# A change to a kernel

A Trainium2 kernel in raw Bass. Each change is traced through the code before it is run; then its result is given, and at the end why.

## The inputs

From the reference program:

~~~python
kernel_name = 'mk_macaron_d1_jaxref_r4_709d52'
~~~

The reference program's inputs, by name, type and shape:

~~~text
L0_attn_hidden_states: float32 [1, 2048, 512]
L0_attn_Wq: float32 [512, 768]
L0_attn_Wk: float32 [512, 768]
L0_attn_Wv: float32 [512, 768]
L0_attn_Wa: float32 [512, 6]
L0_attn_Wb: float32 [512, 6]
L0_attn_Wg: float32 [512, 768]
L0_attn_Wo: float32 [768, 512]
L0_attn_conv_q: float32 [768, 4]
L0_attn_conv_k: float32 [768, 4]
L0_attn_conv_v: float32 [768, 4]
L0_attn_rms_w: float32 [128]
L0_ffn_gate_w: float32 [8, 512]
L0_ffn_gate_b: float32 [8]
L0_ffn_bias: float32 [8]
L0_ffn_w1: float32 [8, 352, 512]
L0_ffn_b1: float32 [8, 352]
L0_ffn_w2: float32 [8, 512, 352]
L0_ffn_b2: float32 [8, 512]
~~~

## The kernel

This version passes the check below. Parts that the changes do not touch are left out, as marked.

~~~python
from contextlib import ExitStack
import numpy as np
import concourse.bass as bass
from concourse import mybir
F32, F16, I32 = mybir.dt.float32, mybir.dt.float16, mybir.dt.int32
ACT = mybir.ActivationFunctionType
ALU = mybir.AluOpType
AX = mybir.AxisListType.X
P = 128
T, D = 2048, 512
E, HID = 8, 352
NT = T // P
KD = D // P
KH = 3
LAST = HID - 2 * P
SLOT_TILES = (2 * T + E * (P - 1)) // P
FW = KD * HID + KH * D
HEADS = 6
PAIRS = HEADS // 2
KINDS = 6
TAPS = 4
CH = 512
NCH = T // CH
TPC = CH // P
HALO = TAPS - 1
NCOL = PAIRS * KINDS * P
NAB = 2 * HEADS
BLOCK = 1024
PIECES = (KD * NCOL + 2 * PAIRS * D) // BLOCK
OWN = 2
PIECE = BLOCK + NAB
STAGES = 3
WSCALE = 256.0
UNSCALE = 1.0 / WSCALE
EPS = 1e-5
MAGIC = 12582912.0
RSQRT_SEED = float(0x5F3759DF)
PI2 = float(2 * np.pi)
LAST_BANKS = (6, 3, 4, 7)
UNITS = PAIRS * NCH
HI_PAD = SLOT_TILES + 1
GSCALE = 2048.0
BEHIND = 4
PEELED = 4
PAIR = 2 * P
NPAIR = NT // 2
BYPE = 2
AHEAD = 8
CUTS = [(at, min(CH, FW - at)) for at in range(0, FW, CH)]
HALVES = ((0, 3 * CH), (3 * CH, FW))
LATER = OWN + BYPE
LOW_BANKS = (6, 7, 0, 1)
FIRST_BANKS = {2: 5, 3: 3}
BY_PE = (2, 5, 8, 11, 14)
BY_DVE = tuple(n for n in range(NT) if n not in BY_PE)
HEAD_START = 4
OUT_ORDER = (0, 1, 2, 3, 4, 6, 5, 7, 9, 8, 10, 12, 11, 13, 15, 14)
SUM_BANKS = (3, 0, 1, 5, 2)
class Chain:
    def __init__(self, eng, sem):
        self.eng, self.sem, self.base, self.n = eng, sem, 0, 0
    def __call__(self, ins):
        self.n += 1
        ins.then_inc(self.sem, 1)
        return self.n
    def wait(self, token=None):
        self.eng.wait_ge(self.sem, self.base + (self.n if token is None else token))
    def loop(self, lo, hi, per, body):
        start, self.n = self.base + self.n, 0
        with self.eng.Fori(lo, hi) as i:
            self.base = start + (i - lo) * per
            body(i)
            assert self.n == per, (self.n, per)
        self.base, self.n = start + (hi - lo) * per, 0
def build(nc, x_in, ffn_w, gate_wT, gate_bias, b1, att_w, conv, rms_w, turns, out):
    ctx = ExitStack()
    with ctx:
        def sb(name, shape, dt=F32):
            return ctx.enter_context(nc.sbuf_tensor(name, shape, dt))
        def sem(name):
            return ctx.enter_context(nc.semaphore(name))
        def dram(name, shape, dt=F32):
            return nc.dram_tensor(name, shape, dt).ap()
# ... lines 84 to 87 left out
        ident = sb("ident", [P, P])
# ... lines 89 to 122 left out
        ATT = PIECES * PIECE
        ARENA = 38700
# ... lines 125 to 127 left out
            def __init__(self, at=0):
                self.at = at
            def __call__(self, shape, dt=F32, rows=P):
                n = int(np.prod(shape))
                words = n if dt != F16 else (n + 1) // 2
                v = space[0:rows, ATT + self.at:ATT + self.at + words]
                self.at += words
                assert self.at <= ARENA, self.at
                if dt != F32:
                    v = v.bitcast(dt)
                if len(shape) > 1:
                    names = " ".join("abcd"[:len(shape)])
                    v = v.rearrange(f"p ({names}) -> p {names}", **dict(zip("abcd", shape)))
                return v
        WEND = E * FW - ATT
# ... lines 143 to 147 left out
        xg = lay([2, D])
        xh, xl = lay([2, D], F16), lay([2, D], F16)
# ... lines 150 to 169 left out
        S, S2, KEY, QP = (lay([NT, E]) for _ in range(4))
# ... lines 171 to 174 left out
        SCL = lay([2, NT])
# ... lines 176 to 228 left out
        bank = [ctx.enter_context(nc.psum_tensor(f"bank{i}", [P, 512], F32)) for i in range(8)]
        def w1(ph, part, k, ev):
            return wflat[ph][:, bass.ds(ev * (2 * FW) + (part * FW + k * HID), HID)]
        def w2(ph, part, c, ev):
            return wflat[ph][:, bass.ds(ev * (2 * FW) + (part * FW + KD * HID + c * D), D)]
        def w_proj(part, k, col):
            at = k * NCOL + col
            return att[:, at // BLOCK, part, at % BLOCK:at % BLOCK + P]
        def w_ab(part, k):
            return att[:, k, part, BLOCK:PIECE]
        def w_out(part, r):
            at = KD * NCOL + r * D
            return att[:, at // BLOCK, part, at % BLOCK:at % BLOCK + D]
        consts = sem("consts")
        params = sem("params")
# ... lines 244 to 246 left out
        w_in = [sem(f"w_in{i}") for i in range(STAGES)]
        w_hi = sem("w_hi")
        w_ready = sem("w_ready")
        w_diff = sem("w_diff")
        w_low = sem("w_low")
        w_save = sem("w_save")
        w_back = [sem(f"w_back{e}") for e in range(E)]
        a_in = sem("a_in")
        a_hi, a_lo = sem("a_hi"), sem("a_lo")
        g_in = [sem(f"g_in{i}") for i in range(NCH)]
        s_rstd = sem("s_rstd")
        s_xn = sem("s_xn")
        g_out = [sem(f"g_out{i}") for i in range(NCH)]
        s_xt = sem("s_xt")
        s_xtc = sem("s_xtc")
        s_gw, s_gwc = sem("s_gw"), sem("s_gwc")
        s_raw, s_rawc = sem("s_raw"), sem("s_rawc")
        s_gate = sem("s_gate")
        s_onehot = sem("s_onehot")
        s_dm = sem("s_dm")
        s_tanh = sem("s_tanh")
        s_count = sem("s_count")
        s_rank = sem("s_rank")
        s_tiles = sem("s_tiles")
        s_ohs = sem("s_ohs")
        s_inv = sem("s_inv")
        s_route = sem("s_route")
        xg_in = [sem("xg_in0"), sem("xg_in1")]
        m_xt, m_z, m_ht, m_y = (sem(n) for n in ("m_xt", "m_z", "m_ht", "m_y"))
        m_xh, m_h, m_hh = (sem(n) for n in ("m_xh", "m_h", "m_hh"))
        m_xl, m_zb, m_hl, m_yo = (sem(n) for n in ("m_xl", "m_zb", "m_hl", "m_yo"))
        s_gates = sem("s_gates")
        s_slotg = sem("s_slotg")
        y_st = [sem("y_st0"), sem("y_st1")]
        dve = sem("dve")
        pool = sem("pool")
        actc = sem("actc")
        cg_in = sem("cg_in")
        c_rstd, c_xn, c_xt, c_xh, c_xl = (sem(n) for n in ("c_rstd", "c_xn", "c_xt", "c_xh", "c_xl"))
        c_ab, c_th, c_sig, c_sgh, c_sgl = (sem(n) for n in ("c_ab", "c_th", "c_sig", "c_sgh", "c_sgl"))
        c_proj, c_ev, c_frac, c_trig, c_conv = (sem(n) for n in ("c_proj", "c_ev", "c_frac", "c_trig", "c_conv"))
        c_bc, c_scan, c_sq, c_sqa, c_ssq = (sem(n) for n in ("c_bc", "c_scan", "c_sq", "c_sqa", "c_ssq"))
        c_ms, c_pow, c_rb, c_root = (sem(n) for n in ("c_ms", "c_pow", "c_rb", "c_root"))
        c_norm, c_out, c_ob, c_x2 = (sem(n) for n in ("c_norm", "c_out", "c_ob", "c_x2"))
        c_xs, c_var, c_pvar = (sem(n) for n in ("c_xs", "c_var", "c_pvar"))
        c_gated, c_oh = (sem(n) for n in ("c_gated", "c_oh"))
        x2_st = [sem("x2_st0"), sem("x2_st1")]
        x1_st = sem("x1_st")
        cy_in = [sem("cy_in0"), sem("cy_in1")]
# ... lines 296 to 307 left out
        def landed(g, times):
            return 16 * (times - 1 if g == 0 else times)
        def rows4(ap, g):
            return ap[bass.ds(g * CH, CH), :].rearrange("(a p) d -> p a d", p=P)
        @block.sync
        def _(sp):
            def fetch_group(ph, g):
                sp.dma_start(lg[ph][:, g], rows4(x_rows if ph else x_in, g)).then_inc(g_in[g], 16)
            def fetch_first(i):
                sp.dma_start(lg[0][:, 0, i], x_in[i * P:(i + 1) * P, :]).then_inc(x_first[i], 16)
            def weights_in(e):
                if OWN <= e - STAGES < LATER:
                    sp.wait_ge(w_low, len(CUTS) * (e - STAGES - OWN + 1))
                elif e >= STAGES:
                    sp.wait_ge(w_ready, e - STAGES + 1 - (BYPE if e - STAGES >= LATER else 0))
                if e == LATER + 2:
                    sp.wait_ge(m_xt, 3)
                sp.dma_start(wstage[:, e % STAGES], ffn_w[e, :, :]).then_inc(w_in[e % STAGES], 16)
            def store_group(ph, g):
                sp.wait_ge(s_xn, NT * ph + TPC * (g + 1))
                sp.dma_start(rows4(xn_rows, g), lg[ph][:, g]).then_inc(g_out[g], 16)
            def slot_weights():
                def turn(j, keep=False):
                    if keep:
                        sp.dma_start(w_saved[bass.ds(j, 1), :, :].rearrange("a p w -> p (a w)"),
                                     wexp[:, bass.ds(j, 1), :].rearrange("p a w -> p (a w)")).then_inc(w_save, 16)
                    sp.wait_ge(a_lo, j + 1)
                    sp.dma_start(apiece, att_w[bass.ds(j, 1), :, :].rearrange("a p w -> p (a w)")).then_inc(a_in, 16)
                sp.wait_ge(s_slotg, 1)
                sp.wait_ge(w_ready, E - BYPE)
                sp.wait_ge(w_low, len(CUTS) * BYPE)
                with sp.Fori(0, E) as j:
# ... lines 340 to 342 left out
            def tiles_landed(k, n):
                marks = [sp.value_load(ready[0:1, par, k, n:n + 1], min_val=16, max_val=32 * SLOT_TILES) for par in (0, 1)]
                return lambda: [sp.wait_ge(y_st[par], marks[par]) for par in (0, 1)]
            def slots_scattered(ph):
                for par in (0, 1):
                    sp.wait_ge(y_st[par], 16 * (ph + 1) * (SLOT_TILES // 2 + 1 - par))
# ... lines 349 to 369 left out
            def group_in(c):
                sp.dma_start(group_rows[c], rows4(x_in, c)).then_inc(cg_in, 16)
            def group_out(c):
                if c == 0:
                    sp.wait_ge(c_half, 3)
                    sp.wait_ge(c_sum, 2)
                else:
                    sp.wait_ge(cy_in[1], 16 * c)
                sp.dma_start(rows4(x_rows, c), group_rows[c]).then_inc(x1_st, 16)
            def next_group_in(c):
                if c > 1:
                    sp.wait_ge(x1_st, 16 * c)
                    sp.wait_ge(c_xn, TPC * c)
                group_in(c)
            def x2_summed(chunks):
                for par in (0, 1):
                    sp.wait_ge(x2_st[par], 16 * (TPC // 2) * chunks)
            def expert_back(e):
                sp.dma_start(wexp2[:, e], w_saved[e, :, :]).then_inc(w_back[e], 16)
            sp.wait_ge(w_save, 16 * E)
            group_in(0)
# ... lines 391 to 424 left out
            for e in (6, 7):
                sp.wait_ge(m_xt, SLOT_TILES + e - 2)
                expert_back(e)
            sp.wait_ge(m_xt, SLOT_TILES + E + 2)
            for g in range(NCH - 1):
                sp.wait_ge(g_out[g], 16 * 2)
# ... lines 431 to 433 left out
            def outputs_in(k, q):
                last_ready[k][q]()
                sp.dma_start(y_last[:, k, 2 * q:2 * q + 2],
                             y_rows[k * T + q * PAIR:k * T + (q + 1) * PAIR, :].rearrange("(a p) d -> p a d", p=P)).then_inc(yl_in[k][q], 16)
            def sum_out(n):
                if n in BY_PE:
                    sp.wait_ge(f_act, BY_PE.index(n) + 1)
                else:
                    sp.wait_ge(f_sum, BY_DVE.index(n) + 1)
                sp.dma_start(out[bass.ds(n * P, P), :], rows_last[n // TPC][:, n % TPC]).then_inc(f_out, 16)
# ... lines 444 to 451 left out
        def _(gp):
            ch = Chain(gp, pool)
            def seq(ins):
                ch(ins)
                ch.wait()
            def select(out_, in_, op, fill, base, pattern, per_row):
                seq(gp.affine_select(out=out_, in_=in_, compare_op=op, fill=fill, base=base, pattern=pattern,
                                     channel_multiplier=per_row))
            def count(out_, base, pattern, per_row):
                return gp.iota(out_, pattern=pattern, base=base, channel_multiplier=per_row,
                               allow_small_or_imprecise_dtypes=True)
# ... lines 463 to 478 left out
            def more_constants():
                sel_rows = sel[:, :, :, :].rearrange("r t p (h c) -> r (t p h) c", h=2)
                for first in (0, 32):
                    select(sel_rows, sel_rows, ALU.not_equal, 1.0, -first, [[-1, NAB], [0, 64]], 1)
                seq(gp.memset(unscale[:, :], 0.0))
                seq(gp.affine_select(out=unscale[:, :], in_=unscale[:, :], compare_op=ALU.not_equal, fill=-UNSCALE, base=0,
                                     pattern=[[-1, P]], channel_multiplier=1))
                seq(gp.memset(minus[:, :], 0.0))
                gp.affine_select(out=minus[:, :], in_=minus[:, :], compare_op=ALU.not_equal, fill=-1.0, base=0,
                                 pattern=[[-1, P]], channel_multiplier=1).then_inc(consts, 1)
                gp.wait_ge(consts, 3)
            def gather(dst, rows, index, done):
                gp.indirect_dma_start(dst, None, rows, bass.IndirectOffsetOnAxis(ap=index, axis=0)).then_inc(done, 16)
            def scatter(ph, t):
                gp.wait_ge(m_yo, SLOT_TILES * ph + t + 3)
                gp.indirect_dma_start(y_rows, bass.IndirectOffsetOnAxis(ap=slot_dst[:, t:t + 1], axis=0),
                                      yo[:, t % 2], None).then_inc(y_st[t % 2], 16)
            def add_outputs(c, k):
                gp.wait_ge(cy_in[0] if k else cg_in, 16 * (c + 1 - k))
                gp.dma_start(xgrp, y_rows[bass.ds(k * T + c * CH, CH), :].rearrange("(a p) d -> p a d", p=P),
                             accum_op=ALU.add).then_inc(cy_in[k], 16)
            def slots(ph):
                for g in range(NCH):
                    gp.wait_ge(g_out[g], 16 * (ph + 1))
                gp.wait_ge(s_route, ph + 1)
                for t in range(SLOT_TILES + BEHIND):
                    if t < SLOT_TILES:
                        if t >= 2:
                            gp.wait_ge(m_xt, SLOT_TILES * ph + t + 1)
                        gather(xg[:, t % 2], xn_rows, slot_src[:, t:t + 1], xg_in[t % 2])
                    if t >= BEHIND:
                        scatter(ph, t - BEHIND)
            def root_of(u):
                gp.wait_ge(c_ms, u + 1)
                gp.tensor_tensor(root_, msq, power[:, :, :], ALU.pow).then_inc(c_pow, 1)
            def std_of(n, par, lo=0, hi=TPC):
                gp.wait_ge(c_var, n + 1)
                gp.tensor_tensor(rstd[:, par, 0, lo:hi], nt4[:, 0, lo:hi], power[:, lo:hi, 0], ALU.pow).then_inc(c_pvar, 1)
            def add_out(c, i):
                n = TPC * c + i
                gp.wait_ge(c_ob, n + 1)
                gp.wait_ge(x1_st, 16 * (c + 1))
                gp.dma_start(x_rows[n * P:(n + 1) * P, :], ob[:, n % 2], accum_op=ALU.add).then_inc(x2_st[n % 2], 16)
# ... lines 522 to 549 left out
        def _(pe):
            def transpose4(dst, src):
                for k in range(KD):
                    last = pe.transpose(dst[:, k * P:(k + 1) * P], src[:, k * P:(k + 1) * P], ident[:, :])
                return last
            def products(dst, terms):
                for n, (a, b) in enumerate(terms):
                    last = pe.matmul(dst, a, b, start=(n == 0), stop=(n == len(terms) - 1))
                return last
            def pair_in(ph, q):
                o = NT * ph
                for n in (2 * q, 2 * q + 1):
# ... lines 562 to 568 left out
                    pe.wait_ge(s_xtc, o + n + 1)
                    rows = x2_tail[:, i] if ph and g == NCH - 1 else lg[ph][:, g, i]
                    transpose4(bank[n % 2], rows).then_inc(s_xt, 1)
            def score(ph, q):
                pe.wait_ge(s_xtc, NT * ph + 2 * q + 4)
                if NPAIR * ph + q:
                    pe.wait_ge(s_rawc, NPAIR * ph + q)
                products(bank[2][0:E, P:P + PAIR],
                         [(gw[:, k, :], xgT[ph][:, q % 2, k, :]) for k in range(KD)]).then_inc(s_raw, 1)
            def score_back(ph, q):
                pe.wait_ge(s_rawc, NPAIR * ph + q + 1)
                for i in (0, 1):
                    n = 2 * q + i
                    last = pe.transpose(bank[2][:, n * E:(n + 1) * E], raws[ph][:, i * P:(i + 1) * P], ident[0:E, 0:E])
                last.then_inc(s_gate, 1)
            def low_piece(e, i):
                n = len(CUTS) * (e - OWN) + i
                at, w = CUTS[i]
                b = LOW_BANKS[n % (4 if n < AHEAD else 2)]
                pe.wait_ge(w_hi, e - OWN + 1)
                if n >= 4:
                    pe.wait_ge(w_low, n - (3 if n < AHEAD else 1))
                pe.matmul(bank[b][:, 0:w], ident[:, :], wstage[:, e % STAGES, at:at + w], start=True, stop=False, skip_group_check=True)
                pe.matmul(bank[b][:, 0:w], unscale[:, :], wexp[:, e, at:at + w], start=False, stop=True,
                          skip_group_check=True).then_inc(w_diff, 1)
            def route(ph):
# ... lines 595 to 600 left out
                    for n in range(AHEAD):
                        low_piece(OWN + n // len(CUTS), n % len(CUTS))
                for k in (0, 1):
                    if k and not ph:
                        for n in range(AHEAD, AHEAD + 2):
                            low_piece(OWN + n // len(CUTS), n % len(CUTS))
                    pe.wait_ge(s_ohs, 2 * ph + k + 1)
                    for t in range(NT):
                        last = pe.matmul(bank[5][:, 0:SLOT_TILES], OHlo[ph][:, k, t, :], OHtok[ph][:, k, t, 0:SLOT_TILES],
                                         start=k + t == 0, stop=k == 1 and t == NT - 1)
                last.then_inc(s_inv, 1)
            def slot_gates(ph, k):
                pe.wait_ge(s_gates, 2 * ph + k + 1)
                for n in range(2 * NT):
                    last = pe.matmul(bank[5][:, KH * P:KH * P + SLOT_TILES], OHlo[ph][:, k, n % NT, :],
                                     OHgate[ph][:, k, n, 0:SLOT_TILES], start=k + n == 0, stop=k == 1 and n == 2 * NT - 1)
                if k:
                    last.then_inc(s_slotg, 1)
            def slots(ph):
                o = SLOT_TILES * ph
                g = (SLOT_TILES // 2 + 1) * ph
                def xt(t, j, par):
                    pe.wait_ge(xg_in[par], 16 * (g - par * ph + j + 1))
                    transpose4(bank[par], xg[:, par]).then_inc(m_xt, 1)
                def expert(t):
                    return pe.value_load(tile_exp[0:1, bass.ds(t, 1)], min_val=0, max_val=E - 1)
                def up(t, par, ev):
                    if isinstance(t, int) and t < E:
                        if ph:
                            pe.wait_ge(w_back[t], 16)
                        elif OWN <= t < OWN + BYPE:
                            pe.wait_ge(w_low, len(CUTS) * (t - OWN + 1))
                        else:
                            pe.wait_ge(w_ready, t + 1 if t < OWN else t + 1 - BYPE)
                    pe.wait_ge(m_xl, o + t + 3)
                    products(bank[2 + par][:, 0:HID],
                             [(a[:, par, k * P:(k + 1) * P], w1(ph, part, k, ev))
                              for k in range(KD) for a, part in ((xh, 0), (xh, 1), (xl, 0))]).then_inc(m_z, 1)
                def ht(t, par):
                    pe.wait_ge(m_h, o + t + 3)
                    for c in range(KH):
                        last = pe.transpose(bank[4 + par][:, c * P:(c + 1) * P], hact[:, par, c * P:(c + 1) * P], ident[:, :])
                    last.then_inc(m_ht, 1)
                def down(t, par, ev):
                    pe.wait_ge(m_hl, o + t + 3)
                    pe.wait_ge(m_yo, o + t + 1)
                    products(bank[6 + par][:, :],
                             [(a[:, par, c, :], w2(ph, part, c, ev)) for c in range(KH)
                              for a, part in ((hh, 0), (hh, 1), (hl, 0))]).then_inc(m_y, 1)
                if not ph:
                    for n in range(AHEAD + 2, BYPE * len(CUTS)):
                        low_piece(OWN + n // len(CUTS), n % len(CUTS))
                pe.wait_ge(s_route, ph + 1)
                slot_gates(ph, 0)
                xt(0, 0, 0)
                slot_gates(ph, 1)
                pe.wait_ge(s_tiles, ph + 1)
                pe.wait_ge(m_xl, o + 2)
                up(0, 0, expert(0))
                xt(1, 0, 1)
                def step(t, j, par, this, after):
                    other = 1 - par
                    ht(t, par)
                    up(t + 1, other, after)
                    if this is None:
                        this = expert(t)
                    xt(t + 2, j + 1, par)
                    down(t, par, this)
                def two_steps(j):
                    after = expert(2 * j + 1)
                    step(2 * j, j, 0, None, after)
                    then = expert(2 * j + 2)
                    step(2 * j + 1, j, 1, after, then)
                for j in range(PEELED):
                    two_steps(j)
                with pe.Fori(PEELED, SLOT_TILES // 2 - 1) as j:
                    two_steps(j)
                t = SLOT_TILES - 3
                this, after, then = expert(t), expert(t + 1), expert(t + 2)
                step(t, t // 2, 0, this, after)
                ht(t + 1, 1)
                up(t + 2, 0, then)
                down(t + 1, 1, after)
                ht(t + 2, 0)
                if ph:
# ... lines 686 to 689 left out
            def first_part(i, k):
                if k == "x":
                    pe.wait_ge(cg_in, 16)
                    if i == 2:
                        pe.wait_ge(c_half, 1)
                    rows = group_rows[0][:, i]
                else:
                    pe.wait_ge(yf_in[k], 16)
                    rows = y_first[:, k, i]
                last = pe.matmul(bank[FIRST_BANKS[i]][:, :], ident[:, :], rows, start=k == "x", stop=k == 1)
                if k == 1:
                    last.then_inc(c_first, 1)
            def first_rest():
                first_part(2, "x")
                first_part(2, 1)
                first_part(3, 0)
                first_part(3, 1)
# ... lines 707 to 719 left out
            def last_sums():
                for m in range(len(BY_PE)):
                    if m:
                        last_part(m, "x")
                    last_part(m, 0)
                    last_part(m, 1)
            def transpose_tile(c, i):
                pe.wait_ge(c_xn, TPC * c + i + 1)
                if i == 3:
                    pe.wait_ge(c_xl, TPC * c + 1)
                elif c:
                    pe.wait_ge(c_ev, KINDS * (PAIRS * c - 1) + 4 + i)
                for k in range(KD):
                    last = pe.matmul(bank[i % 3][:, k * P:(k + 1) * P], xnt[:, i % 2, k * P:(k + 1) * P], ident[:, :],
                                     start=k == 0, stop=k == KD - 1, is_transpose=True)
                last.then_inc(c_xt, 1)
            def leave_low(c, i):
                pe.wait_ge(c_xh, TPC * c + i + 1)
                pe.matmul(bank[i % 3][:, :].rearrange("p (k c) -> p k c", k=KD), minus[:, :],
                          xT[c % 2][:, 0, :, i * P:(i + 1) * P], start=False, stop=True,
                          skip_group_check=True).then_inc(c_xs, 1)
            def terms(c, weights):
                x = xT[c % 2]
                return [(weights(part, k), x[:, half, k, :]) for k in range(KD) for part, half in ((0, 0), (1, 0), (0, 1))]
            def logits(c):
                pe.wait_ge(c_xl, TPC * (c + 1))
                products(bank[2][0:NAB, :], terms(c, w_ab)).then_inc(c_ab, 1)
            def project(u, kind):
                c, p = divmod(u, PAIRS)
                m = KINDS * u + kind
                if p == 0 and kind == 0:
                    pe.wait_ge(c_xl, TPC * (c + 1))
                if p == 0 and kind == 2:
                    pe.wait_ge(c_th, c + 1)
                if m >= 3:
                    pe.wait_ge(c_ev, m - 2)
                col = (p * KINDS + kind) * P
                products(bank[m % 3][:, :], terms(c, lambda part, k: w_proj(part, k, col))).then_inc(c_proj, 1)
            def spread(u):
                c, p = divmod(u, PAIRS)
                pe.wait_ge(c_sgl, c + 1)
                if u:
                    pe.wait_ge(c_scan, u)
                products(bank[3][:, :], [(sel[:, 1, p, :], sigab)])
                products(bank[4][:, :], [(sel[:, 0, p, :], sigab)]).then_inc(c_bc, 1)
            def mean_square(u):
                pe.wait_ge(c_sqa, u + 1)
                for i in range(TPC):
                    last = products(bank[5][:, 2 * i:2 * i + 2], [(sqa[:, i * P:(i + 1) * P], heads)])
                last.then_inc(c_ssq, 1)
            def spread_roots(u):
                pe.wait_ge(c_rb, u + 1)
                for i in range(TPC):
                    last = pe.transpose(bank[5][:, i * P:(i + 1) * P], rootb[:, i].rearrange("p h c -> p (h c)"), ident[:, :])
                last.then_inc(c_root, 1)
            def project_out(c, i):
                n = TPC * c + i
                pe.wait_ge(c_norm, PAIRS * (c + 1))
                if n >= 2:
                    pe.wait_ge(c_ob, n - 1)
                products(bank[6 + i % 2][:, :],
                         [(a[:, r, i * P:(i + 1) * P], w_out(part, r))
                          for r in range(2 * PAIRS) for a, part in ((oh[c % 2], 0), (oh[c % 2], 1), (ol[c % 2], 0))]).then_inc(c_out, 1)
            def project_last(c, units, start, stop):
                for i in range(TPC):
                    todo = [(a[:, r, i * P:(i + 1) * P], w_out(w, r)) for r in units
                            for a, w in ((oh[c % 2], 0), (oh[c % 2], 1), (ol[c % 2], 0))]
                    for n, (a, b) in enumerate(todo):
                        last = pe.matmul(bank[LAST_BANKS[i]][:, :], a, b, start=start and n == 0, stop=stop and n == len(todo) - 1)
                    if stop:
                        last.then_inc(c_out, 1)
# ... lines 791 to 889 left out
            pe.wait_ge(gw_in, 16)
            products(bank[4][:, 0:E], [(ones[:, :], gw[:, k, :]) for k in range(KD)]).then_inc(s_gw, 1)
            for q in range(NPAIR + 2):
                if q < NPAIR:
# ... lines 894 to 912 left out
        def _(act):
            ch = Chain(act, actc)
            def split_high(e):
                act.wait_ge(w_in[e % STAGES], 16 * (e // STAGES + 1))
                act.activation(wexp[:, e, 0:FW], wstage[:, e % STAGES], ACT.Copy, scale=WSCALE).then_inc(w_hi, 1)
            def low_piece(e, i):
                n = len(CUTS) * (e - OWN) + i
                at, w = CUTS[i]
                b = LOW_BANKS[n % (4 if n < AHEAD else 2)]
                act.wait_ge(w_diff, n + 1)
                act.activation(wexp[:, e, FW + at:FW + at + w], bank[b][:, 0:w], ACT.Copy, scale=WSCALE).then_inc(w_low, 1)
            def half_high(e, h):
                lo, hi = HALVES[h]
                act.wait_ge(w_in[e % STAGES], 16 * (e // STAGES + 1))
                act.activation(wexp[:, e, lo:hi], wstage[:, e % STAGES, lo:hi], ACT.Copy, scale=WSCALE).then_inc(w_hi, 1)
            def normalise_row(ph, n):
                g, i = divmod(n, TPC)
                act.wait_ge(s_rstd, NCH * ph + g + 1)
                act.wait_ge(s_xt, NT * ph + n + 1)
                rows = x2_tail[:, i] if ph and g == NCH - 1 else lg[ph][:, g, i]
                act.activation(lg[ph][:, g, i], rows, ACT.Identity, scale=rstd[:, g, 0, i:i + 1],
                               bias=rstd[:, g, 1, i:i + 1]).then_inc(s_xn, 1)
            def copy_pair(ph, q):
                if NPAIR * ph + q >= 2:
                    act.wait_ge(s_raw, NPAIR * ph + q - 1)
                for i in (0, 1):
                    n = 2 * q + i
                    act.wait_ge(s_xt, NT * ph + n + 1)
                    act.activation(xgT[ph][:, q % 2, :, i * P:(i + 1) * P],
                                   bank[n % 2][:, :].rearrange("p (k c) -> p k c", k=KD), ACT.Copy).then_inc(s_xtc, 1)
            def copy_raws(ph, q):
                act.wait_ge(s_raw, NPAIR * ph + q + 1)
                if NPAIR * ph + q:
                    act.wait_ge(s_gate, NPAIR * ph + q)
                act.activation(raws[ph], bank[2][0:E, P:P + PAIR], ACT.Copy).then_inc(s_rawc, 1)
            def slots(ph):
                o = SLOT_TILES * ph
                def x_high(t, par):
                    act.wait_ge(m_xt, o + t + 3)
                    act.wait_ge(m_z, o + t + 1)
                    act.activation(xh[:, par], bank[par][:, :], ACT.Copy).then_inc(m_xh, 1)
                def silu(t, par):
                    act.wait_ge(m_zb, o + t + 3)
                    act.wait_ge(m_ht, o + t + 1)
                    act.activation(hact[:, par, 0:HID], z[:, par], ACT.Silu).then_inc(m_h, 1)
                def h_high(t, par):
                    act.wait_ge(m_ht, o + t + 3)
                    act.wait_ge(m_y, o + t + 1)
                    act.activation(hh[:, par].rearrange("p a b -> p (a b)"), bank[4 + par][:, 0:KH * P], ACT.Copy).then_inc(m_hh, 1)
                def piece(q):
                    act.wait_ge(a_in, 16 * (q + 1))
                    act.activation(att[:, bass.ds(q, 1), 0, :].rearrange("p a w -> p (a w)"), apiece, ACT.Copy, scale=WSCALE).then_inc(a_hi, 1)
                def step(t, par):
                    h_high(t, par)
                    x_high(t + 2, par)
                    silu(t + 1, 1 - par)
                x_high(0, 0)
                silu(0, 0)
                x_high(1, 1)
                for t in range(2 * PEELED):
                    step(t, t % 2)
                    if not ph:
                        for e, h in {0: ((5, 0),), 1: ((5, 1), (6, 0)), 2: ((6, 1),), 3: ((7, 0),), 4: ((7, 1),)}.get(t, ()):
                            half_high(e, h)
                split = PEELED if ph else PEELED + PIECES
                if not ph:
                    act.wait_ge(w_ready, E - BYPE)
                    act.wait_ge(w_low, len(CUTS) * BYPE)
                    with act.Fori(PEELED, split) as j:
                        step(2 * j, 0)
                        step(2 * j + 1, 1)
                        piece(j - PEELED)
                with act.Fori(split, SLOT_TILES // 2 - 1) as j:
                    step(2 * j, 0)
                    step(2 * j + 1, 1)
                t = SLOT_TILES - 3
                step(t, 0)
                h_high(t + 1, 1)
                silu(t + 2, 0)
                h_high(t + 2, 0)
            def normalise(c, i):
                act.wait_ge(c_rstd, c + 2 if c else 1 + i // 2)
                if TPC * c + i >= 2:
                    act.wait_ge(c_xt, TPC * c + i - 1)
                rows = group_rows[c][:, i] if c or i < 2 else bank[FIRST_BANKS[i]][:, :]
                act.activation(xnt[:, i % 2], rows, ACT.Identity, scale=rstd[:, 0, 0, i:i + 1],
                               bias=rstd[:, 0, 1, i:i + 1]).then_inc(c_xn, 1)
            def first_rows(i):
                act.activation(group_rows[0][:, i], bank[FIRST_BANKS[i]][:, :], ACT.Copy).then_inc(c_sum, 1)
            def last_rows(m):
                n = BY_PE[m]
                act.wait_ge(f_pe, m + 1)
                act.activation(rows_last[n // TPC][:, n % TPC], bank[SUM_BANKS[m]][:, :], ACT.Copy).then_inc(f_act, 1)
            def x_high(c, i):
                act.wait_ge(c_xt, TPC * c + i + 1)
                act.activation(xT[c % 2][:, 0, :, i * P:(i + 1) * P], bank[i % 3][:, :].rearrange("p (k c) -> p k c", k=KD),
                               ACT.Copy).then_inc(c_xh, 1)
            def x_low(c, i):
                act.wait_ge(c_xs, TPC * (c - 1) + i + 1)
                act.activation(xT[c % 2][:, 1, :, i * P:(i + 1) * P], bank[i % 3][:, :].rearrange("p (k c) -> p k c", k=KD),
                               ACT.Copy).then_inc(c_xl, 1)
            def sigmoids(c):
                act.wait_ge(c_ab, c + 1)
                act.activation(abt[0:NAB], bank[2][0:NAB, :], ACT.Tanh, scale=0.5 * UNSCALE).then_inc(c_th, 1)
                act.wait_ge(c_th, c + 1)
                ch(act.activation(abs_[0:NAB], abt[0:NAB], ACT.Copy, scale=0.5, bias=0.5))
                ch.wait()
                if c:
                    act.wait_ge(c_bc, PAIRS * c)
                act.activation(sigab[0:NAB], abs_[0:NAB], ACT.Copy).then_inc(c_sgh, 1)
            def evacuate(u, kind):
                c, p = divmod(u, PAIRS)
# ... lines 1025 to 1041 left out
            def trig(u):
                act.wait_ge(c_frac, u + 1)
                if u:
                    act.wait_ge(c_scan, u)
                act.activation(spin[:, 0], ang[:, u % 2], ACT.Sin, scale=PI2)
                ch(act.activation(turned, ang[:, u % 2], ACT.Abs))
                ch.wait()
                act.activation(spin[:, 1], turned, ACT.Sin, scale=-PI2, bias=half_pi[:, 0:1]).then_inc(c_trig, 1)
            def squares(u):
                act.wait_ge(c_scan, u + 1)
                act.activation(sqs, res[:, u % PAIRS], ACT.Square).then_inc(c_sq, 1)
            def mean_squares(u):
                act.wait_ge(c_ssq, u + 1)
                act.activation(msq.rearrange("p a b -> p (a b)"), bank[5][:, 0:2 * TPC], ACT.Identity,
                               bias=epsc[:, 0:1]).then_inc(c_ms, 1)
            def repeat_roots(u):
                act.wait_ge(c_pow, u + 1)
                if u:
                    act.wait_ge(c_root, u)
                act.activation(rootb, root_.unsqueeze(3).to_broadcast([P, TPC, 2, P // 2]), ACT.Copy).then_inc(c_rb, 1)
            def gate_high(u):
                c, p = divmod(u, PAIRS)
                act.wait_ge(c_gated, u + 1)
                if c >= 2:
                    act.wait_ge(c_out, TPC * (c - 1))
                if u == PAIRS:
                    act.wait_ge(x1_st, 16)
                act.activation(oh[c % 2][:, 2 * p:2 * p + 2], on, ACT.Copy).then_inc(c_oh, 1)
            def out_tile(c, i):
                n = TPC * c + i
                act.wait_ge(c_out, n + 1)
                if n >= 2:
                    act.wait_ge(x2_st[n % 2], 16 * (n // 2))
                act.activation(ob[:, n % 2], bank[6 + i % 2][:, :], ACT.Copy, scale=UNSCALE).then_inc(c_ob, 1)
            def attention():
                normalise(0, 0)
# ... lines 1078 to 1213 left out
        def _(v):
            ch = Chain(v, dve)
            def seq(ins):
                ch(ins)
                ch.wait()
            def stats(rows):
                for i in range(TPC):
                    ch(v.bn_stats(bst[:, i], rows[:, i]))
                ch.wait()
            def split_low(e):
                v.wait_ge(w_in[e % STAGES], 16 * (e // STAGES + 1))
                seq(v.tensor_scalar(wexp[:, e, 0:FW], wstage[:, e % STAGES], WSCALE, None, ALU.mult))
                v.scalar_tensor_tensor(wexp[:, e, FW:2 * FW], wstage[:, e % STAGES], WSCALE, wexp[:, e, 0:FW],
                                       ALU.mult, ALU.subtract).then_inc(w_ready, 1)
            def low_cut(e, i):
                at, w = CUTS[i]
                v.wait_ge(w_hi, BYPE + 1 + (0 if e == LATER else 2 * (e - LATER) - (1 if at < HALVES[1][0] else 0)))
                last = v.scalar_tensor_tensor(wexp[:, e, FW + at:FW + at + w], wstage[:, e % STAGES, at:at + w], WSCALE,
                                              wexp[:, e, at:at + w], ALU.mult, ALU.subtract)
                if i == len(CUTS) - 1:
                    last.then_inc(w_ready, 1)
            def round_down(dst, src, tmp_):
                seq(v.tensor_scalar(tmp_, src, -63.5, 1.0 / P, ALU.add, ALU.mult))
                seq(v.tensor_scalar(dst, tmp_, MAGIC, MAGIC, ALU.add, ALU.subtract))
            def route(ph):
                def bc(x):
                    return x.unsqueeze(2).to_broadcast([P, NT, E])
# ... lines 1241 to 1252 left out
                seq(v.reduce_max(k1, S2, AX))
                v.tensor_tensor(dm, k1, m1, ALU.subtract).then_inc(s_dm, 1)
                seq(v.tensor_tensor(KEY, S2, bc(k1), ALU.is_equal))
                seq(v.tensor_tensor(KEY, KEY, desc[:, :, :], ALU.mult))
# ... lines 1257 to 1319 left out
            def marks(ph):
                seq(v.tensor_scalar(posf, SCL, 63.5, 1.0 / P, ALU.add, ALU.mult))
                seq(v.tensor_scalar(posf, posf, MAGIC, MAGIC, ALU.add, ALU.subtract))
                seq(v.tensor_tensor(posf, posf, st8[:, E - 2:E].unsqueeze(2).to_broadcast([P, 2, NT]), ALU.add))
                seq(v.tensor_scalar(hi_f, posf, 0.5, -0.25, ALU.mult, ALU.add))
                seq(v.tensor_scalar(hi_f, hi_f, MAGIC, MAGIC, ALU.add, ALU.subtract))
                seq(v.tensor_tensor(posf, posf, hi_f, ALU.subtract))
                v.tensor_scalar(ready[:, 1], hi_f, 16.0, 16.0 * (SLOT_TILES // 2) * ph, ALU.mult, ALU.add)
                v.tensor_scalar(ready[:, 0], posf, 16.0, 16.0 * (SLOT_TILES // 2 + 1) * ph, ALU.mult, ALU.add).then_inc(s_ready, 1)
            def slots(ph):
                o = SLOT_TILES * ph
                def x_low(t, par):
                    v.wait_ge(m_xh, o + t + 1)
                    v.tensor_tensor(xl[:, par], bank[par][:, :], xh[:, par], ALU.subtract).then_inc(m_xl, 1)
                def add_bias(t, par):
                    ev = v.value_load(tile_exp[0:1, bass.ds(t, 1)], min_val=0, max_val=E - 1)
                    v.wait_ge(m_z, o + t + 3)
                    v.wait_ge(m_h, o + t + 1)
                    v.scalar_tensor_tensor(z[:, par], bank[2 + par][:, 0:HID], UNSCALE, b1_bc[:, bass.ds(ev * HID, HID)],
                                           ALU.mult, ALU.add).then_inc(m_zb, 1)
                def h_low(t, par):
                    v.wait_ge(m_hh, o + t + 1)
                    v.tensor_tensor(hl[:, par].rearrange("p a b -> p (a b)"), bank[4 + par][:, 0:KH * P],
                                    hh[:, par].rearrange("p a b -> p (a b)"), ALU.subtract).then_inc(m_hl, 1)
                def y_out(t, j, par):
                    v.wait_ge(m_y, o + t + 3)
                    if not (ph == 0 and isinstance(j, int) and j == 0):
                        v.wait_ge(y_st[par], 16 * ((SLOT_TILES // 2 + 1 - par) * ph + j))
                    v.tensor_scalar(yo[:, par], bank[6 + par][:, :], UNSCALE / GSCALE, slot_gate[:, bass.ds(t, 1)],
                                    ALU.mult, ALU.mult).then_inc(m_yo, 1)
                def piece(q):
                    v.wait_ge(a_hi, q + 1)
                    v.scalar_tensor_tensor(att[:, bass.ds(q, 1), 1, :].rearrange("p a w -> p (a w)"), apiece, WSCALE,
                                           att[:, bass.ds(q, 1), 0, :].rearrange("p a w -> p (a w)"), ALU.mult, ALU.subtract).then_inc(a_lo, 1)
                def cut(t, i):
                    n = 4 * t + i
                    if not ph and isinstance(t, int) and n < (E - LATER) * len(CUTS):
                        low_cut(LATER + n // len(CUTS), n % len(CUTS))
                def step(t, j, par):
                    h_low(t, par)
                    cut(t, 0)
                    add_bias(t + 1, 1 - par)
                    cut(t, 1)
                    x_low(t + 2, par)
                    cut(t, 2)
                    y_out(t, j, par)
                    cut(t, 3)
                for g in range(NCH):
                    v.wait_ge(g_out[g], 16 * (ph + 1))
                v.memset(hact[:, :, HID:HID + 1], 1.0)
                seq(v.memset(hact[:, :, HID + 1:KH * P], 0.0))
                v.wait_ge(b1_in[ph], 16)
                x_low(0, 0)
                marks(ph)
                add_bias(0, 0)
                x_low(1, 1)
                v.wait_ge(s_slotg, ph + 1)
                seq(v.tensor_copy(slot_gate[:, :], bank[5][:, KH * P:KH * P + SLOT_TILES]))
                for t in range(2 * PEELED):
                    step(t, t // 2, t % 2)
                split = PEELED if ph else PEELED + PIECES
                if not ph:
                    with v.Fori(PEELED, split) as j:
                        step(2 * j, j, 0)
                        step(2 * j + 1, j, 1)
                        piece(j - PEELED)
                with v.Fori(split, SLOT_TILES // 2 - 1) as j:
                    step(2 * j, j, 0)
                    step(2 * j + 1, j, 1)
                t = SLOT_TILES - 3
                step(t, t // 2, 0)
                h_low(t + 1, 1)
                add_bias(t + 2, 0)
                y_out(t + 1, t // 2, 1)
                h_low(t + 2, 0)
                if ph:
                    for n in BY_DVE[:HEAD_START]:
# ... lines 1397 to 1414 left out
            def last_sum(n, k):
                g, i = divmod(n, TPC)
                rows = rows_last[g][:, i]
                if not k and g < NCH - 1:
                    v.wait_ge(g_in[g], landed(g, 3))
                v.wait_ge(yl_in[k][n // 2], 16)
                last = v.tensor_tensor(rows, rows, y_last[:, k, n], ALU.add)
                if k:
                    last.then_inc(f_sum, 1)
                else:
                    ch(last)
            def variance(rows):
                stats(rows)
                moments()
            def moments(lo=0, hi=TPC):
                a, t1 = nt4[:, 0, lo:hi], nt4[:, 2, lo:hi]
                ch(v.tensor_tensor(mv[:, lo:hi, 0], bst[:, lo:hi, 1], bst[:, lo:hi, 4], ALU.add))
                ch(v.tensor_tensor(mv[:, lo:hi, 1], bst[:, lo:hi, 1], bst[:, lo:hi, 4], ALU.subtract))
                seq(v.tensor_tensor(a, bst[:, lo:hi, 2], bst[:, lo:hi, 5], ALU.add))
                ch(v.scalar_tensor_tensor(t1, mv[:, lo:hi, 1], 0.25, mv[:, lo:hi, 1], ALU.mult, ALU.mult))
                seq(v.tensor_scalar(a, a, 1.0 / D, EPS, ALU.mult, ALU.add))
                v.tensor_tensor(a, a, t1, ALU.add).then_inc(c_var, 1)
            def offset(n, par, done, lo=0, hi=TPC):
                v.wait_ge(c_pvar, n + 1)
                v.scalar_tensor_tensor(rstd[:, par, 1, lo:hi], mv[:, lo:hi, 0], -0.5, rstd[:, par, 0, lo:hi], ALU.mult, ALU.mult).then_inc(done, 1)
            def first_stats(i):
                if i < 2:
                    rows = group_rows[0][:, i]
                else:
                    v.wait_ge(c_first, i - 1)
                    rows = bank[FIRST_BANKS[i]][:, :]
                ch(v.bn_stats(bst[:, i], rows))
            def first_low(i):
                at = slice(i * P, (i + 1) * P)
                v.wait_ge(c_xh, i + 1)
                v.tensor_tensor(xT[0][:, 1, :, at], bank[i % 3][:, :].rearrange("p (k c) -> p k c", k=KD), xT[0][:, 0, :, at],
                                ALU.subtract).then_inc(c_xl, 1)
            def first_chunk():
                ch.wait()
# ... lines 1454 to 1472 left out
            def sigmoids_low(c):
                v.wait_ge(c_sgh, c + 1)
                v.tensor_tensor(sigab[32:32 + NAB], abs_[0:NAB], sigab[0:NAB], ALU.subtract).then_inc(c_sgl, 1)
            def convolve(u, between=None, behind=None):
                p, par = u % PAIRS, u % 2
                a = ang[:, par]
                def angle_tap(kind, j):
                    seq(v.scalar_tensor_tensor(a, raw[:, p, kind, j:j + CH], cang[:, p, kind, j:j + 1], a, ALU.mult, ALU.add))
                def value_tap(eo, j):
                    return ch(v.scalar_tensor_tensor(vcon[:, par, eo], raw[:, p, 2 + eo, j:j + CH], conv_sb[:, p, 2 + eo, j:j + 1],
                                                     vcon[:, par, eo], ALU.mult, ALU.add))
# ... lines 1484 to 1490 left out
                seq(v.tensor_scalar(tmp[:, 1], a, MAGIC, MAGIC, ALU.add, ALU.subtract))
                v.tensor_tensor(a, a, tmp[:, 1], ALU.subtract).then_inc(c_frac, 1)
                if behind:
                    behind()
# ... lines 1495 to 1523 left out
            def normalise_gate(u, between=None):
                p = u % PAIRS
                v.wait_ge(c_root, u + 1)
                for eo in (0, 1):
                    ch(v.scalar_tensor_tensor(on[:, eo], res[:, p, eo], rms_sb[:, eo:eo + 1], bank[5][:, :], ALU.mult, ALU.mult))
                if between:
                    between()
                v.wait_ge(c_ev, KINDS * (u + 1))
                ch.wait()
                v.tensor_tensor(on, on, sg[:, p], ALU.mult).then_inc(c_gated, 1)
            def add_squares(u):
                v.wait_ge(c_sq, u + 1)
                v.tensor_tensor(sqa, sqs[:, 0], sqs[:, 1], ALU.add).then_inc(c_sqa, 1)
            def gate_low(u):
                c, p = divmod(u, PAIRS)
                v.wait_ge(c_oh, u + 1)
                v.tensor_tensor(ol[c % 2][:, 2 * p:2 * p + 2], on, oh[c % 2][:, 2 * p:2 * p + 2], ALU.subtract).then_inc(c_norm, 1)
            def group_stats(g):
                v.wait_ge(g_in[g], landed(g, 2))
                stats(lg[1][:, g])
# ... lines 1544 to 1567 left out
                def tail_tile(i):
                    v.wait_ge(c_out, NT - TPC + i + 1)
                    v.scalar_tensor_tensor(x2_tail[:, i], bank[LAST_BANKS[i]][:, :], UNSCALE, xgrp[:, i], ALU.mult, ALU.add).then_inc(c_x2, 1)
# ... lines 1571 to 1638 left out
def kernel(**inputs):
    import concourse.bacc as bacc
    from concourse.bass_utils import run_bass_kernel_spmd as run
    def given(name):
        return np.asarray(inputs["L0_" + name])
    w1 = given("ffn_w1").transpose(2, 0, 1).reshape(KD, P, E, HID).transpose(2, 1, 0, 3).reshape(E, P, KD * HID)
# ... lines 1645 to 1648 left out
    def pairs(w, eo):
        return w[:, eo::2].reshape(w.shape[0], PAIRS, 1, P)
# ... lines 1651 to 1662 left out
    turn = np.tile(freq / (2 * np.pi), 2)
# ... lines 1664 to 1676 left out
    args = [nc.dram_tensor(k, a.shape, mybir.dt.from_np(a.dtype), kind="ExternalInput").ap() for k, a in arrays.items()]
    out = nc.dram_tensor("out", (T, D), F32, kind="ExternalOutput").ap()
# ... lines 1679 to 1682 left out
~~~

## The check

Each version is built for the chip and then run in the instruction-level simulator with its race detector on. The run must end, and the outputs must be finite and agree with the reference within bounds. A version can fail by a data race, a semaphore race, a deadlock, NaN or inf, wrong values, a read of memory that it has not written, or a refusal by the build. The simulator fills memory that was never written with NaN and refuses most reads of bytes that still belong to an earlier tile.

## Change 1, to the kernel above

~~~diff
--- before.py
+++ after.py
@@ -268,6 +268,7 @@
         s_count = sem("s_count")
         s_rank = sem("s_rank")
         s_tiles = sem("s_tiles")
+        h_xt, h_xh, h_xl = (sem(n) for n in ("h_xt", "h_xh", "h_xl"))
         s_ohs = sem("s_ohs")
         s_inv = sem("s_inv")
         s_route = sem("s_route")
@@ -622,6 +623,13 @@
                 def xt(t, j, par):
                     pe.wait_ge(xg_in[par], 16 * (g - par * ph + j + 1))
                     transpose4(bank[par], xg[:, par]).then_inc(m_xt, 1)
+                def first_xt():
+                    pe.wait_ge(xg_in[0], 16 * (g + 1))
+                    for k in range(KD):
+                        last = pe.transpose(bank[0][:, k * P:(k + 1) * P], xg[:, 0, k * P:(k + 1) * P], ident[:, :])
+                        if k == KD // 2 - 1:
+                            last.then_inc(h_xt, 1)
+                    last.then_inc(m_xt, 1)
                 def expert(t):
                     return pe.value_load(tile_exp[0:1, bass.ds(t, 1)], min_val=0, max_val=E - 1)
                 def up(t, par, ev):
@@ -636,6 +644,17 @@
                     products(bank[2 + par][:, 0:HID],
                              [(a[:, par, k * P:(k + 1) * P], w1(ph, part, k, ev))
                               for k in range(KD) for a, part in ((xh, 0), (xh, 1), (xl, 0))]).then_inc(m_z, 1)
+                def first_up(ev):
+                    pe.wait_ge(w_back[0] if ph else w_ready, 16 if ph else 1)
+                    for k in range(KD):
+                        if k == 0:
+                            pe.wait_ge(h_xl, ph + 1)
+                        if k == KD // 2:
+                            pe.wait_ge(m_xl, o + 3)
+                        for n, (a, part) in enumerate(((xh, 0), (xh, 1), (xl, 0))):
+                            last = pe.matmul(bank[2][:, 0:HID], a[:, 0, k * P:(k + 1) * P], w1(ph, part, k, ev),
+                                             start=k + n == 0, stop=k == KD - 1 and n == 2)
+                    last.then_inc(m_z, 1)
                 def ht(t, par):
                     pe.wait_ge(m_h, o + t + 3)
                     for c in range(KH):
@@ -652,12 +671,12 @@
                         low_piece(OWN + n // len(CUTS), n % len(CUTS))
                 pe.wait_ge(s_route, ph + 1)
                 slot_gates(ph, 0)
-                xt(0, 0, 0)
-                slot_gates(ph, 1)
+                first_xt()
                 pe.wait_ge(s_tiles, ph + 1)
                 pe.wait_ge(m_xl, o + 2)
-                up(0, 0, expert(0))
+                first_up(expert(0))
                 xt(1, 0, 1)
+                slot_gates(ph, 1)
                 def step(t, j, par, this, after):
                     other = 1 - par
                     ht(t, par)
@@ -951,6 +970,12 @@
                     act.wait_ge(m_xt, o + t + 3)
                     act.wait_ge(m_z, o + t + 1)
                     act.activation(xh[:, par], bank[par][:, :], ACT.Copy).then_inc(m_xh, 1)
+                def first_x_high():
+                    act.wait_ge(h_xt, ph + 1)
+                    act.wait_ge(m_z, o + 1)
+                    act.activation(xh[:, 0, 0:D // 2], bank[0][:, 0:D // 2], ACT.Copy).then_inc(h_xh, 1)
+                    act.wait_ge(m_xt, o + 3)
+                    act.activation(xh[:, 0, D // 2:D], bank[0][:, D // 2:D], ACT.Copy).then_inc(m_xh, 1)
                 def silu(t, par):
                     act.wait_ge(m_zb, o + t + 3)
                     act.wait_ge(m_ht, o + t + 1)
@@ -966,7 +991,7 @@
                     h_high(t, par)
                     x_high(t + 2, par)
                     silu(t + 1, 1 - par)
-                x_high(0, 0)
+                first_x_high()
                 silu(0, 0)
                 x_high(1, 1)
                 for t in range(2 * PEELED):
@@ -1369,7 +1394,10 @@
                 v.memset(hact[:, :, HID:HID + 1], 1.0)
                 seq(v.memset(hact[:, :, HID + 1:KH * P], 0.0))
                 v.wait_ge(b1_in[ph], 16)
-                x_low(0, 0)
+                v.wait_ge(h_xh, ph + 1)
+                v.tensor_tensor(xl[:, 0, 0:D // 2], bank[0][:, 0:D // 2], xh[:, 0, 0:D // 2], ALU.subtract).then_inc(h_xl, 1)
+                v.wait_ge(m_xh, o + 1)
+                v.tensor_tensor(xl[:, 0, D // 2:D], bank[0][:, D // 2:D], xh[:, 0, D // 2:D], ALU.subtract).then_inc(m_xl, 1)
                 marks(ph)
                 add_bias(0, 0)
                 x_low(1, 1)
~~~

### Trace

1. The diff, hunk by hunk.
- Hunk 1: three new semaphores `h_xt`, `h_xh`, `h_xl`.
- Hunk 2: PE `first_xt`: the same four fp32 transposes into `bank[0]`; transpose k = 1 (`KD // 2 - 1`) increments `h_xt`, k = 3 increments `m_xt`.
- Hunk 3: PE `first_up`: twelve matmuls into `bank[2][:, 0:352]`; waits on `h_xl` at k = 0 and on `m_xl >= o + 3` at k = 2.
- Hunk 4: PE order becomes `first_xt`, `first_up`, `xt(1, 0, 1)`, `slot_gates(ph, 1)` (`bank[5]`, `s_slotg`).
- Hunks 5 and 6: ACT `first_x_high` replaces `x_high(0, 0)`; two copies out of `bank[0]`, columns 0:256 and 256:512; increments `h_xh`, `m_xh`.
- Hunk 7: DVE replaces `x_low(0, 0)` by two half subtractions out of `bank[0]`; increments `h_xl`, `m_xl`.

2. Constants. `SLOT_TILES = (4096 + 8 * 127) // 128 = 39`, so o = 0 or 39 and g = 20 * ph. The waits of the passing code (`m_xt >= o + t + 3`, `m_xl >= o + t + 3`, against `m_xh >= o + t + 1`) imply that `m_xt` and `m_xl` stand at 2 before the first tile and `m_xh` at 0. The lines that set the 2 are left out. Does `first_xt` keep the gather wait? `xt(0, 0, 0)` waited for `16 * (g + 1)`, which is 16 and 336, and `first_xt` waits for the same values. `first_up` waits for `w_ready >= 1` or `w_back[0] >= 16`, as `up(0, 0, ...)` did at t = 0.

3. Increments per phase. `m_xt`, `m_xh`, `m_xl` and `m_z` each still receive one increment for tile 0. `h_xt`, `h_xh` and `h_xl` receive one per phase and are waited on at `ph + 1`: 1, then 2. Each has a single producer, so each wait can be met by one increment only. No instruction carries two increments: `h_xt` sits on k = 1 and `m_xt` on k = 3. Three more semaphores are small against the 256 on the core, of which some are reserved; the full count cannot be formed because of the omitted lines.

4. Operands. ACT reads fp32 PSUM and writes fp16 `xh` in SBUF. DVE takes one PSUM input and one SBUF input. The half boundary is element 256, which is byte 1024 in the bank and byte 512 in `xh` and `xl`, all aligned. Columns 0:256 of `bank[0]` are written by transposes k = 0 and 1 before `h_xt`. `xh[:, 0, 0:256]` is written before `h_xh` and `xl[:, 0, 0:256]` before `h_xl`. No new read meets unwritten bytes.

5. PE against ACT on `bank[0]`. `bank[0]` is `[P, 512]` fp32, which is one 2 KiB bank on all four quadrants. In phase 0, PE issues k = 0 (columns 0:128), k = 1 (128:256, `h_xt` becomes 1), k = 2 (256:384) and k = 3 (384:512, `m_xt` becomes 3). No wait stands between k = 1 and k = 2. ACT passes `act.wait_ge(h_xt, ph + 1)` and `act.wait_ge(m_z, o + 1)`, then reads `bank[0][:, 0:D // 2]`.
Is that read kept apart from the writes of k = 2 and 3? The line `act.wait_ge(m_xt, o + 3)` comes after the first copy, so it guards only the second. The `m_z` wait at 1 lies below the value 3 that tile 0 produces, and tile 0's matmuls need this very copy, so it cannot follow k = 3. PE waits for nothing from ACT until `h_xl` in `first_up`, after k = 3 has been issued.
The Trainium skill, "PSUM — Partial Sum Buffer", states that two engines on one bank and quadrant collide even at disjoint columns, and that PSUM is to be guarded by bank rather than by address. The ACT read of columns 0:256 and the PE writes of columns 256:512 cover all 128 partitions of one bank with no order between them. This is a bank conflict. In the passing code `x_high(0, 0)` waited for `m_xt >= o + 3`, after all four transposes.

6. ACT against DVE on `bank[0]`. DVE passes `v.wait_ge(h_xh, ph + 1)` and reads columns 0:256. ACT meanwhile passes `m_xt >= o + 3` and reads columns 256:512. Does either wait for the other? ACT has no wait on `h_xl`, and DVE's wait on `m_xh >= o + 1` comes after its first subtraction. The same skill page counts a ScalarE read against a VectorE read in one bank and quadrant as a collision. In the passing code `x_low` read the bank only after `m_xh`, when ACT had finished with it. This is a second unordered pair on the same bank. DVE's first read is also ordered only behind k = 1 (through `h_xt` and `h_xh`), not behind k = 3.

7. SBUF halves. Matmuls k = 0 and 1 read `xh` and `xl` columns 0:256 after `h_xl`, which follows `h_xh`. Matmuls k = 2 and 3 read columns 256:512 after `m_xl >= o + 3`, which follows `m_xh`. The halves are disjoint bytes, and each is ordered behind its writer. `start=k + n == 0` marks the first matmul only, the stop flag marks the twelfth, and the term order equals that of `products` in `up`. The later overwrite of `bank[0]` by `xt(2, ...)` follows PE's wait on `m_xl >= o + 3`, which comes after both engines' reads in their program order.

8. The moved `slot_gates(ph, 1)`. Can a cycle form? DVE runs both halves, `marks`, `add_bias(0, 0)` (needs `m_z >= o + 3` from `first_up`), `x_low(1, 1)` (needs `m_xh >= o + 2`), then waits on `s_slotg`. PE reaches `slot_gates(ph, 1)` after `xt(1, 0, 1)`, whose gather at t = 1 has no `m_xt` wait. None of these needs `s_slotg`. The increments of `s_gates` are in the omitted part of `route`. SP's `slot_weights` waits on `s_slotg >= 1` and only starts later.
Is the `bank[5]` group disturbed? Between its two halves PE now writes banks 0, 2 and 1; `ht(0, 0)` writes `bank[4]`. `ht(1, 1)` into `bank[5]` waits for `m_h >= o + 4`, which needs `add_bias(1, 1)` in DVE's `step(0, ...)`, and that comes after the `seq` copy into `slot_gate`. The accumulation stays whole and no deadlock shows.

9. Weighing. Counts, operands, values and the reordering close. Two pairs of accesses to `bank[0]` have no order between them on any schedule, and both occur at the first slot tile of phase 0. First is ACT's read of columns 0:256 against transposes k = 2 and 3; second is DVE's first read against ACT's second copy. The bytes are disjoint, so the values could come out right if the detector compared addresses only; the Trainium skill does not say how the detector resolves PSUM. By the bank rule the forecast is a failure as a PSUM bank conflict, a data race, at `first_x_high`.

Verdict before the run: it fails with a data race (chance of passing: 14 in 100).

### Result

The version failed with a data race.

~~~text
PsumBankConflict: PSUM bank conflict (core 0): Activation READ(bank0) and the earlier PE WRITE(bank0) both use PSUM bank 0, partitions 0-31, and nothing orders them: the earlier instruction is PE instruction #211 and engine Activation is only synchronized with PE instructions through #209.
Prior Instruction I-1701 :  PE Matmult out=[dt.float32@bank0_set+384:[[512, 128], [1, 128]]] in=[dt.float32@ident_set:[[128, 128], [1, 128]], dt.float32@space_set+39184:[[51132, 128], [1, 128]]] start_tensor_calc=True stop_tensor_calc=True is_transpose=True tile_size=(128, 128) tile_position=(0, 0)  update:S[m_xt]++1
Current Instruction I-7321 : ACT Activation wait:S[m_z]>=1 out=[dt.float16@space_set+79648:[[102264, 128], [1, 256]]] in=[dt.float32@bank0_set:[[512, 128], [1, 256]], 0, 1, 0] func=ActivationFunctionType.Copy  update:S[h_xh]++1
~~~

## Trying a fix

Step 5 found it: `I-7321`, updating `h_xh`, is ACT's first half copy; PE #211, `bank0_set+384`, updating `m_xt`, is transpose k = 3, while ACT is synchronized only through #209, k = 1. Step 6's ACT/DVE pair is the same slip. Separate banks for the halves cure both.

~~~diff
--- before.py
+++ after.py
@@ -627,5 +627,5 @@
                     pe.wait_ge(xg_in[0], 16 * (g + 1))
                     for k in range(KD):
-                        last = pe.transpose(bank[0][:, k * P:(k + 1) * P], xg[:, 0, k * P:(k + 1) * P], ident[:, :])
+                        last = pe.transpose(bank[k // (KD // 2)][:, k * P:(k + 1) * P], xg[:, 0, k * P:(k + 1) * P], ident[:, :])
                         if k == KD // 2 - 1:
                             last.then_inc(h_xt, 1)
@@ -976,5 +976,5 @@
                     act.activation(xh[:, 0, 0:D // 2], bank[0][:, 0:D // 2], ACT.Copy).then_inc(h_xh, 1)
                     act.wait_ge(m_xt, o + 3)
-                    act.activation(xh[:, 0, D // 2:D], bank[0][:, D // 2:D], ACT.Copy).then_inc(m_xh, 1)
+                    act.activation(xh[:, 0, D // 2:D], bank[1][:, D // 2:D], ACT.Copy).then_inc(m_xh, 1)
                 def silu(t, par):
                     act.wait_ge(m_zb, o + t + 3)
@@ -1398,5 +1398,5 @@
                 v.tensor_tensor(xl[:, 0, 0:D // 2], bank[0][:, 0:D // 2], xh[:, 0, 0:D // 2], ALU.subtract).then_inc(h_xl, 1)
                 v.wait_ge(m_xh, o + 1)
-                v.tensor_tensor(xl[:, 0, D // 2:D], bank[0][:, D // 2:D], xh[:, 0, D // 2:D], ALU.subtract).then_inc(m_xl, 1)
+                v.tensor_tensor(xl[:, 0, D // 2:D], bank[1][:, D // 2:D], xh[:, 0, D // 2:D], ALU.subtract).then_inc(m_xl, 1)
                 marks(ph)
                 add_bias(0, 0)
~~~

The second half uses `bank[1]`, so PE writes there while ACT reads `bank[0]`, and ACT reads there while DVE reads `bank[0]`. `xt(1, 0, 1)` overwrites it only after `m_xl >= o + 3`. Low piece 7 is evacuated before piece 9 starts. Risks are a left-out reader of `bank[1]` and storage shared with `OHgate`, which `slot_gates(ph, 1)` now reads later. Neither is visible, so passing is likely. Chance of passing: 77 in 100.

The patched version passed the check.

The run confirms that splitting tile 0 over `bank[0]` and `bank[1]` leaves no conflict that the check reports; the patched version was not run on a chip. The patch cures the fault with no added wait, keeping the half handover and the moved `slot_gates(ph, 1)`. It gives up only having `bank[1]` free during tile 0. No run tested the step 6 pair alone. The forecast's two risks rested on left-out lines.

## Why change 1 failed

The deciding rule is in the Trainium skill, "PSUM — Partial Sum Buffer": two engines must be ordered per bank and quadrant, whatever the columns. On a chip, accesses that overlap in time end in an error status, and the colliding reads mostly return wrong data. Before the change, `x_high` waited for all four transposes and `x_low` for the whole ScalarE copy.

The trace in hindsight. Step 5 decided it. Step 9's count of two unordered pairs is short: VectorE's first subtraction against transposes k = 2 and 3, noted at the end of step 6, is a third, and the patched version removes it too. Step 2 inferred the starting value 2 of `m_xt` and `m_xl` from the printed waits, because the lines that set it are left out; step 8 relied on unseen `s_gates` increments. The result settles the doubt of step 9: the detector compares by bank and quadrant, not by address. The pair of step 6 was not reported and was not run alone; in the patched version its two reads fall in banks 1 and 0. The patched version keeps the moved `slot_gates(ph, 1)`, which supports step 8 in the simulator only.

To carry over. When a PSUM tile is handed over in column halves with an earlier semaphore, check that the half being read lies in a different bank or quadrant from the half that another engine may still write or read, or that a wait orders the two accesses. Disjoint columns of one bank do not separate the accesses.
